# Graph attention layer with ELU, residual addition and layer normalisation

A Trainium2 kernel in raw Bass, and a series of changes to it. Each change is traced through the code, then its result is given.

The kernel handles 8192 nodes as eight groups of 1024 query nodes and, within a group, eight steps of eight 128-row key blocks. The prologue forms `v_all` and `r_all` from `x_t`, which aliases `wts`, then ScalarE turns adjacency slots into masks and VectorE builds weight tiles with one max-min instruction per key block. TensorE accumulates the weighted sums and the denominator into `acc[0]` and `acc[1]`, alternating by group. VectorE interleaves the epilogue of group g - 1 (division, ELU, residual, statistics, normalisation) with the weights of group g, while gpsimd loads `x_res` and stores `o` in two halves. Counting semaphores order all of it; most same-engine dependencies on VectorE go through `s_pre` in the prologue and `s_epi` in the epilogue.

## The reference

~~~python
import numpy as np
import jax
import jax.numpy as jnp
def _softmax(x, axis=-1):
    return jax.nn.softmax(x, axis=axis)
def _gelu(x):
    return jax.nn.gelu(x, approximate=True)
def _silu(x):
    return jax.nn.silu(x)
def _sigmoid(x):
    return jax.nn.sigmoid(x)
def _layernorm(x, axis=-1, eps=1e-5):
    m = jnp.mean(x, axis=axis, keepdims=True)
    v = jnp.var(x, axis=axis, keepdims=True)
    return (x - m) / jnp.sqrt(v + eps)
def _scatter_add(tgt, idx, src, axis=0):
    return tgt.at[idx].add(src)
def _segment_sum(src, seg, n):
    return jax.ops.segment_sum(src, seg, n)
kernel_name = 'mk_adj_resnorm_d1_adj_128_955b45'
def setup_inputs(seed: int = 0):
    np.random.seed(seed)
    _w = jnp.asarray
    def _rec_inputs():
        import jax
        import jax.numpy as jnp
        _gk = jax.random.key(seed)
        x = -0.000929 + 1 * jax.random.normal(jax.random.fold_in(_gk, 1), (8192, 128), jnp.float32)
        _w = (1.0 + jnp.arange(8192, dtype=jnp.float32)) ** -0.5
        _w = _w / _w.mean()
        _pij = jnp.clip(0.000976562 * _w[:, None] * _w[None, :], 0.0, 1.0)
        _a = jax.random.uniform(jax.random.fold_in(_gk, 2), (8192, 8192)) < _pij
        adj = _a.astype(jnp.int32)
        return x, adj
    x, adj = _rec_inputs()
    def _L0_gnn_setup():
        import jax, jax.numpy as jnp
        import numpy as np
        NEG_INF = -1000000000.0
        key = jax.random.key(seed)
        k1, k2, k3, k4 = jax.random.split(key, 4)
        N, Fin, Fout = (8192, 128, 128)
        h = jax.random.normal(k1, (N, Fin), dtype=jnp.float32)
        adj = jax.random.randint(k2, (N, N), 0, 2, dtype=jnp.int32)
        W = jax.random.normal(k3, (Fin, Fout), dtype=jnp.float32) * (1.0 / np.sqrt(Fin))
        a = jax.random.normal(k4, (2 * Fout,), dtype=jnp.float32) * (1.0 / np.sqrt(2 * Fout))
        return {'h': h, 'adj': adj, 'W': W, 'a': a}
    _L0_gnn_all = _L0_gnn_setup()
    _L0_gnn_in = {k: v for k, v in _L0_gnn_all.items() if k in ('W', 'a', )}
    del _L0_gnn_all
    return {
        "x": x,
        "adj": adj,
        "L0_gnn_W": _L0_gnn_in["W"],
        "L0_gnn_a": _L0_gnn_in["a"],
    }
def reference(x, adj, L0_gnn_W, L0_gnn_a):
    import jax
    import jax.numpy as jnp
    def _L0_gnn_ref(h, adj, W, a):
        import jax, jax.numpy as jnp
        import numpy as np
        NEG_INF = -1000000000.0
        Fout = W.shape[1]
        Wh = h @ W
        a1, a2 = (a[:Fout], a[Fout:])
        s_key = Wh @ a1
        s_qry = Wh @ a2
        e = jax.nn.leaky_relu(s_qry[:, None] + s_key[None, :], negative_slope=0.2)
        scores = jnp.where(adj > 0, e, jnp.float32(NEG_INF))
        attention = jax.nn.softmax(scores, axis=1)
        h_prime = attention @ Wh
        return jax.nn.elu(h_prime)
    x = _layernorm(x + _L0_gnn_ref(x, adj, L0_gnn_W, L0_gnn_a), axis=-1)
    return x
_drawn_inputs = setup_inputs
def setup_inputs(seed=0):
    import zlib
    import numpy as np
    out = dict(_drawn_inputs(seed))
    spreads = {}
    factors = {}
    for name, (base, spread) in spreads.items():
        noise = np.random.default_rng([zlib.crc32(name.encode()), seed]).standard_normal(out[name].shape)
        drawn = base * np.exp(spread * noise) if base else spread * noise
        out[name] = jnp.asarray(drawn.astype(out[name].dtype))
    for name, factor in factors.items():
        out[name] = (out[name] * factor).astype(out[name].dtype)
    return out
~~~

## The kernel

This version passes the check below.

~~~python
from contextlib import ExitStack
import concourse.bass as bass
from concourse import mybir
def build(nc, xT, x, adjT, W, WT, a, out):
    F32, BF16, I32 = mybir.dt.float32, mybir.dt.bfloat16, mybir.dt.int32
    ALU, ACT, AX = mybir.AluOpType, mybir.ActivationFunctionType, mybir.AxisListType
    P = 128
    N, D = x.shape
    GQ = 1024
    NG = N // GQ
    T = GQ // P
    NB = N // P
    BPC = 2
    SLOTS = 4
    BPS = BPC * SLOTS
    SPG = NB // BPS
    STEPS = NG * SPG
    E = D + 1
    QC = 512
    CPQ = 4
    QUARTERS = N // (QC * CPQ)
    KPP = QC // P
    SLOPE = 0.8
    OPEN = 2.0 ** 96
    LIMIT = 2.0 ** 95
    EPS = 1e-5
    ctx = ExitStack()
    with ctx:
        def sb(name, shape, dt=F32):
            return ctx.enter_context(nc.sbuf_tensor(name, shape, dt))
        def sem(name):
            return ctx.enter_context(nc.semaphore(name))
        w_ext = sb("w_ext", [P, E])
        w_t = sb("w_t", [P, D])
        a_t = sb("a_t", [P, 2])
        wa2 = sb("wa2", [P, P])
        r_all = sb("r_all", [P, N])
        v_all = sb("v_all", [P, NB, E])
        kcol = sb("kcol", [P, NB])
        bcol = sb("bcol", [P, NB])
        ucol = sb("ucol", [P, NB])
        kmax_p = sb("kmax_p", [P, 1])
        kmax = sb("kmax", [P, 1])
        rbias = sb("rbias", [P, 1])
        xsum_q = sb("xsum_q", [P, QUARTERS])
        xsum = sb("xsum", [P, 1])
        xmean = sb("xmean", [P, P])
        wh_mean = sb("wh_mean", [P, D])
        eps = sb("eps", [P, 1])
        adj = sb("adj", [P, SLOTS, BPC * GQ], I32)
        mask = sb("mask", [P, SLOTS, BPC * GQ], BF16)
        wts = sb("wts", [P, BPS, GQ])
        x_t = wts[:, :, :].rearrange("p b q -> p (b q)")
        x_res = sb("x_res", [P, 2, GQ])
        h = sb("h", [P, GQ])
        neg = sb("neg", [P, GQ])
        y = sb("y", [P, GQ])
        o = sb("o", [P, 2, GQ])
        den = sb("den", [P, T])
        lone = sb("lone", [P, T])
        rden = sb("rden", [P, T])
        stats = sb("stats", [P, T, 6])
        msum = sb("msum", [P, T])
        mdif = sb("mdif", [P, T])
        qsum = sb("qsum", [P, T])
        mean = sb("mean", [P, T])
        var = sb("var", [P, T])
        std = sb("std", [P, T])
        rstd = sb("rstd", [P, T])
        acc = [ctx.enter_context(nc.psum_tensor(f"acc{i}", [P, T, 256], F32)) for i in range(2)]
        s_w = sem("weights_loaded")
        s_xt = [sem(f"xT_loaded{i}") for i in range(QUARTERS)]
        s_adj = [sem(f"adj_loaded{i}") for i in range(SLOTS)]
        s_wa = sem("wa_in_psum")
        s_wext = sem("w_ext_ready")
        s_whp = sem("wh_piece_in_psum")
        s_qp = sem("q_piece_in_psum")
        s_whc = sem("wh_piece_copied")
        s_qc = sem("q_piece_copied")
        s_kp = sem("kmax_of_partitions")
        s_km = sem("kmax_ready")
        s_kc = sem("kprime_ready")
        s_bu = sem("b_and_u_ready")
        s_re = sem("r_exponential_ready")
        s_v = sem("v_scaled")
        s_xm = sem("xmean_ready")
        s_mp = sem("wh_mean_in_psum")
        s_pre = sem("vector_prologue_steps")
        s_mask = sem("masks_ready")
        s_wts = sem("weight_tiles_ready")
        s_used = sem("weight_tiles_used")
        s_epi = sem("vector_epilogue_steps")
        s_neg = sem("neg_ready")
        s_exp = sem("exp_ready")
        s_var = sem("variance_ready")
        s_std = sem("std_ready")
        s_xr = [sem(f"x_res_loaded{i}") for i in range(2)]
        s_o = sem("out_tile_ready")
        s_st = [sem(f"out_stored{i}") for i in range(2)]
        block = ctx.enter_context(nc.Block())
        @block.sync
        def _(sp):
            sp.dma_start(w_t[:, :], WT).then_inc(s_w, 16)
            sp.dma_start(a_t[:, :], a).then_inc(s_w, 16)
            sp.dma_start(w_ext[:, 0:D], W).then_inc(s_w, 16)
            for i in range(QUARTERS):
                n = N // QUARTERS
                sp.dma_start(x_t[:, i * n:(i + 1) * n], xT[:, i * n:(i + 1) * n]).then_inc(s_xt[i], 16)
            for c in range(SLOTS):
                sp.dma_start(adj[:, c, :], adjT[c, :, :]).then_inc(s_adj[c], 16)
            with sp.Fori(1, STEPS) as s:
                for c in range(SLOTS):
                    sp.wait_ge(s_mask, SLOTS * s + (c - SLOTS + 1))
                    sp.dma_start(adj[:, c, :], adjT[bass.ds(SLOTS * s + c, 1), :, :].rearrange("o p n -> (o p) n"))\
                        .then_inc(s_adj[c], 16)
        @block.gpsimd
        def _(pool):
            pool.wait_ge(s_kp, 1)
            nc.gpsimd.partition_all_reduce(kmax[:, :], kmax_p[:, :], P, bass.bass_isa.ReduceOp.max).then_inc(s_km, 1)
            pool.wait_ge(s_bu, 1)
            for s in range(SPG):
                v = v_all[:, s * BPS:(s + 1) * BPS, :]
                nc.gpsimd.tensor_tensor(v, v, bcol[:, s * BPS:(s + 1) * BPS].unsqueeze(2).to_broadcast([P, BPS, E]),
                                        ALU.mult).then_inc(s_v, 1)
            xg = x.rearrange("(g t p) d -> g p t d", t=T, p=P)
            og = out.rearrange("(g t p) d -> g p t d", t=T, p=P)
            def load(par, g):
                pool.dma_start(x_res[:, par, :].rearrange("p (t d) -> p t d", d=D),
                               xg[bass.ds(g, 1), :, :, :].rearrange("o p t d -> (o p) t d")).then_inc(s_xr[par], 16)
            def store(par, g):
                pool.wait_ge(s_o, g + 1)
                pool.dma_start(og[bass.ds(g, 1), :, :, :].rearrange("o p t d -> (o p) t d"),
                               o[:, par, :].rearrange("p (t d) -> p t d", d=D)).then_inc(s_st[par], 16)
            load(0, 0)
            load(1, 1)
            with pool.Fori(0, NG // 2 - 1) as gp:
                for par in range(2):
                    store(par, 2 * gp + par)
                    pool.wait_ge(s_var, 2 * gp + (par + 1))
                    load(par, 2 * gp + (par + 2))
            for par in range(2):
                store(par, NG - 2 + par)
            for par in range(2):
                pool.wait_ge(s_st[par], 16 * (NG // 2))
        @block.scalar
        def _(act):
            for n in range(QUARTERS * CPQ):
                act.wait_ge(s_qp, n + 1)
                nc.scalar.copy(r_all[:, n * QC:(n + 1) * QC], acc[1][:, 2 * (n % 4):2 * (n % 4) + 2, :]
                               .rearrange("p t c -> p (t c)")).then_inc(s_qc, 1)
            act.wait_ge(s_kc, 1)
            nc.scalar.activation(bcol[:, :], kcol[:, :], ACT.Exp)
            nc.scalar.activation(ucol[:, :], kcol[:, :], ACT.Exp, scale=-SLOPE).then_inc(s_bu, 1)
            act.wait_ge(s_qc, QUARTERS * CPQ)
            for i in range(SLOTS):
                r = r_all[:, i * (N // SLOTS):(i + 1) * (N // SLOTS)]
                nc.scalar.activation(r, r, ACT.Exp, bias=rbias[:, :], scale=SLOPE).then_inc(s_re, 1)
            def masks(s, first=False):
                for c in range(SLOTS):
                    act.wait_ge(s_adj[c], 16 * s + 16)
                    if not first:
                        act.wait_ge(s_wts, BPS * s + (BPC * (c + 1) - BPS))
                    nc.scalar.activation(mask[:, c, :], adj[:, c, :], ACT.Relu, scale=OPEN).then_inc(s_mask, 1)
            def exp_part(g):
                act.wait_ge(s_neg, g + 1)
                nc.scalar.activation(neg[:, :], neg[:, :], ACT.Exp).then_inc(s_exp, 1)
            def std_part(g):
                act.wait_ge(s_var, g + 1)
                nc.scalar.activation(std[:, :], var[:, :], ACT.Sqrt, bias=eps[:, :]).then_inc(s_std, 1)
            masks(0, first=True)
            with act.Fori(1, SPG) as s:
                masks(s)
            with act.Fori(1, NG) as g:
                for k in range(3):
                    masks(SPG * g + k)
                exp_part(g - 1)
                masks(SPG * g + 3)
                std_part(g - 1)
                with act.Fori(4, SPG) as k:
                    masks(SPG * g + k)
            exp_part(NG - 1)
            std_part(NG - 1)
        @block.vector
        def _(dve):
            steps = [0]
            def after(ins):
                steps[0] += 1
                ins.then_inc(s_pre, 1)
                dve.wait_ge(s_pre, steps[0])
            nc.vector.memset(eps[:, :], EPS)
            dve.wait_ge(s_w, 48)
            dve.wait_ge(s_wa, 1)
            nc.vector.tensor_copy(w_ext[:, D:E], acc[0][:, 0, 0:1])
            nc.vector.tensor_copy(wa2[:, :], acc[0][:, 0, 1:2].to_broadcast([P, P])).then_inc(s_wext, 1)
            for n in range(QUARTERS * CPQ):
                dve.wait_ge(s_whp, n + 1)
                nc.vector.tensor_copy(v_all[:, n * KPP:(n + 1) * KPP, :],
                                      acc[0][:, KPP * (n % 2):KPP * (n % 2) + KPP, 0:E]).then_inc(s_whc, 1)
                if n % CPQ == CPQ - 1:
                    i = n // CPQ
                    dve.wait_ge(s_xt[i], 16)
                    after(nc.vector.reduce_sum(xsum_q[:, i:i + 1], x_t[:, i * QC * CPQ:(i + 1) * QC * CPQ], AX.X))
            dve.wait_ge(s_whc, QUARTERS * CPQ)
            nc.vector.reduce_max(kmax_p[:, :], v_all[:, :, D], AX.X).then_inc(s_kp, 1)
            after(nc.vector.reduce_sum(xsum[:, :], xsum_q[:, :], AX.X))
            nc.vector.tensor_scalar(xmean[:, :], xsum[:, 0:1].to_broadcast([P, P]), 1.0 / N, None, ALU.mult)\
                .then_inc(s_xm, 1)
            dve.wait_ge(s_km, 1)
            nc.vector.tensor_scalar(rbias[:, :], kmax[:, :], SLOPE, None, ALU.mult)
            after(nc.vector.tensor_scalar(kcol[:, :], v_all[:, :, D], kmax[:, 0:1], None, ALU.subtract))
            nc.vector.memset(v_all[:, :, D:E], 1.0).then_inc(s_kc, 1)
            dve.wait_ge(s_bu, 1)
            nc.vector.tensor_scalar(ucol[:, :], ucol[:, :], LIMIT, None, ALU.min)
            for i in range(SLOTS):
                r = r_all[:, i * (N // SLOTS):(i + 1) * (N // SLOTS)]
                dve.wait_ge(s_re, i + 1)
                nc.vector.tensor_scalar(r, r, LIMIT, None, ALU.min)
            dve.wait_ge(s_mp, 1)
            after(nc.vector.tensor_copy(wh_mean[:, :], acc[1][:, 0, 0:D]))
            def weights(g, k, first=False):
                s = SPG * g + k
                for b in range(BPS):
                    if b % BPC == 0:
                        dve.wait_ge(s_mask, SLOTS * s + (b // BPC + 1))
                    if not first:
                        dve.wait_ge(s_used, BPS * s + (b - BPS + 1))
                    nc.vector.scalar_tensor_tensor(
                        out=wts[:, b, :], in0=r_all[:, bass.ds(g * GQ, GQ)], scalar=ucol[:, bass.ds(k * BPS + b, 1)],
                        in1=mask[:, b // BPC, (b % BPC) * GQ:(b % BPC + 1) * GQ], op0=ALU.max, op1=ALU.min,
                    ).then_inc(s_wts, 1)
            EPI = 11
            def chain(g, n, ins):
                ins.then_inc(s_epi, 1)
                dve.wait_ge(s_epi, EPI * g + n)
            def tiles(ap):
                return ap.rearrange("p (t d) -> p t d", d=D)
            def wide(ap):
                return ap.unsqueeze(2).to_broadcast([P, T, D])
            def attend(g, par):
                A = acc[par]
                dve.wait_ge(s_used, NB * g + NB)
                chain(g, 1, nc.vector.tensor_scalar(lone[:, :], A[:, :, D], 0.0, None, ALU.is_equal))
                chain(g, 2, nc.vector.tensor_tensor(den[:, :], A[:, :, D], lone[:, :], ALU.add))
                chain(g, 3, nc.vector.reciprocal(rden[:, :], den[:, :]))
                nc.vector.tensor_tensor(tiles(y[:, :]), wh_mean[:, :].unsqueeze(1).to_broadcast([P, T, D]),
                                        wide(lone[:, :]), ALU.mult)
                ins = nc.vector.tensor_tensor(tiles(h[:, :]), A[:, :, 0:D], wide(rden[:, :]), ALU.mult)
                chain(g, 4, ins)
                chain(g, 5, nc.vector.tensor_tensor(h[:, :], h[:, :], y[:, :], ALU.add))
                nc.vector.tensor_scalar(neg[:, :], h[:, :], 0.0, None, ALU.min).then_inc(s_neg, 1)
            def residual(g, par, turn):
                dve.wait_ge(s_exp, g + 1)
                chain(g, 6, nc.vector.scalar_tensor_tensor(out=y[:, :], in0=h[:, :], scalar=0.0, in1=neg[:, :],
                                                           op0=ALU.max, op1=ALU.add))
                dve.wait_ge(s_xr[par], 16 * turn + 16)
                ins = nc.vector.scalar_tensor_tensor(out=y[:, :], in0=y[:, :], scalar=-1.0, in1=x_res[:, par, :],
                                                     op0=ALU.add, op1=ALU.add)
                chain(g, 7, ins)
                for t in range(T):
                    last = nc.vector.bn_stats(stats[:, t, :], y[:, t * D:(t + 1) * D])
                chain(g, 8, last)
                m_e, m_o, q_e, q_o = (stats[:, :, i] for i in (1, 4, 2, 5))
                nc.vector.tensor_tensor(msum[:, :], m_e, m_o, ALU.add)
                nc.vector.tensor_tensor(mdif[:, :], m_e, m_o, ALU.subtract)
                chain(g, 9, nc.vector.tensor_tensor(qsum[:, :], q_e, q_o, ALU.add))
                nc.vector.tensor_scalar(mean[:, :], msum[:, :], 0.5, None, ALU.mult)
                chain(g, 10, nc.vector.scalar_tensor_tensor(out=mdif[:, :], in0=mdif[:, :], scalar=0.25,
                                                            in1=mdif[:, :], op0=ALU.mult, op1=ALU.mult))
                nc.vector.scalar_tensor_tensor(out=var[:, :], in0=qsum[:, :], scalar=1.0 / D, in1=mdif[:, :],
                                               op0=ALU.mult, op1=ALU.add).then_inc(s_var, 1)
            def normalise(g, par, turn):
                dve.wait_ge(s_std, g + 1)
                chain(g, 11, nc.vector.reciprocal(rstd[:, :], std[:, :]))
                dve.wait_ge(s_st[par], 16 * turn)
                for t in range(T):
                    last = nc.vector.tensor_scalar(o[:, par, t * D:(t + 1) * D], y[:, t * D:(t + 1) * D],
                                                   mean[:, t:t + 1], rstd[:, t:t + 1], ALU.subtract, ALU.mult)
                last.then_inc(s_o, 1)
            def group(g, par, turn):
                weights(g, 0)
                weights(g, 1)
                attend(g - 1, par)
                weights(g, 2)
                residual(g - 1, par, turn)
                weights(g, 3)
                normalise(g - 1, par, turn)
                with dve.Fori(4, SPG) as k:
                    weights(g, k)
            weights(0, 0, first=True)
            with dve.Fori(1, SPG) as k:
                weights(0, k)
            with dve.Fori(0, NG // 2 - 1) as gp:
                group(2 * gp + 1, 0, gp)
                group(2 * gp + 2, 1, gp)
            group(NG - 1, 0, NG // 2 - 1)
            attend(NG - 1, 1)
            residual(NG - 1, 1, NG // 2 - 1)
            normalise(NG - 1, 1, NG // 2 - 1)
        @block.tensor
        def _(pe):
            pe.wait_ge(s_w, 48)
            nc.tensor.matmul(acc[0][:, 0, 0:2], w_t[:, :], a_t[:, :], start=True, stop=True).then_inc(s_wa, 1)
            pe.wait_ge(s_wext, 1)
            for n in range(QUARTERS * CPQ):
                if n % CPQ == 0:
                    pe.wait_ge(s_xt[n // CPQ], 16)
                if n >= 2:
                    pe.wait_ge(s_whc, n - 1)
                for b in range(KPP):
                    c = (n * KPP + b) * P
                    last = nc.tensor.matmul(acc[0][:, KPP * (n % 2) + b, 0:E], x_t[:, c:c + P], w_ext[:, :],
                                            start=True, stop=True)
                last.then_inc(s_whp, 1)
                if n >= 4:
                    pe.wait_ge(s_qc, n - 3)
                nc.tensor.matmul(acc[1][:, 2 * (n % 4):2 * (n % 4) + 2, :].rearrange("p t c -> p (t c)"), wa2[:, :],
                                 x_t[:, n * QC:(n + 1) * QC], start=True, stop=True).then_inc(s_qp, 1)
            pe.wait_ge(s_xm, 1)
            pe.wait_ge(s_qc, QUARTERS * CPQ)
            nc.tensor.matmul(acc[1][:, 0, 0:D], xmean[:, :], w_ext[:, 0:D], start=True, stop=True).then_inc(s_mp, 1)
            def products(g, par, k, begin=False, end=False):
                s = SPG * g + k
                for b in range(BPS):
                    pe.wait_ge(s_wts, BPS * s + (b + 1))
                    for t in range(T):
                        last = nc.tensor.matmul(acc[par][:, t, 0:E], wts[:, b, t * P:(t + 1) * P],
                                                v_all[:, bass.ds(BPS * k + b, 1), :].rearrange("p o e -> p (o e)"),
                                                start=begin and b == 0 and t % 2 == 0,
                                                stop=end and b == BPS - 1, skip_group_check=True)
                    last.then_inc(s_used, 1)
            def group(g, par):
                products(g, par, 0, begin=True)
                with pe.Fori(1, SPG - 1) as k:
                    products(g, par, k)
                products(g, par, SPG - 1, end=True)
            pe.wait_ge(s_v, 1)
            products(0, 0, 0, begin=True)
            with pe.Fori(1, SPG - 1) as k:
                pe.wait_ge(s_v, k + 1)
                products(0, 0, k)
            pe.wait_ge(s_v, SPG)
            products(0, 0, SPG - 1, end=True)
            group(1, 1)
            with pe.Fori(1, NG // 2) as gp:
                for par in range(2):
                    pe.wait_ge(s_neg, 2 * gp + (par - 1))
                    group(2 * gp + par, par)
def kernel(x, adj, L0_gnn_W, L0_gnn_a):
    import numpy as np
    import concourse.bacc as bacc
    from concourse.bass_utils import run_bass_kernel_spmd
    x, adj, W, a = (np.asarray(v) for v in (x, adj, L0_gnn_W, L0_gnn_a))
    n, d = x.shape
    P, GQ, BPC = 128, 1024, 2
    adjT = adj.T.reshape(n // P // BPC, BPC, P, n // GQ, GQ).transpose(3, 0, 2, 1, 4)
    arrays = {
        "xT": np.ascontiguousarray(x.T),
        "x": np.ascontiguousarray(x),
        "adjT": np.ascontiguousarray(adjT).reshape(-1, P, BPC * GQ),
        "W": np.ascontiguousarray(W),
        "WT": np.ascontiguousarray(W.T),
        "a": np.ascontiguousarray(a.reshape(2, d).T),
    }
    nc = bacc.Bacc("TRN2", target_bir_lowering=False, num_devices=1)
    args = [nc.dram_tensor(k, v.shape, mybir.dt.from_np(v.dtype), kind="ExternalInput").ap()
            for k, v in arrays.items()]
    out = nc.dram_tensor("out", (n, d), mybir.dt.float32, kind="ExternalOutput").ap()
    build(nc, *args, out)
    return run_bass_kernel_spmd(nc, [arrays], core_ids=[0]).results[0]["out"]
~~~

## The check

Each version is built for the chip and then run in the instruction-level simulator with its race detector on. The run must end, and the outputs must be finite and agree with the reference within bounds. A version can fail by a data race (a PSUM bank conflict among them), a semaphore race, a deadlock, NaN or inf, wrong values, a read of memory that it has not written, or a refusal by the build. The simulator fills memory that was never written with NaN and refuses most reads of bytes that still belong to an earlier tile.

## Change 1, to the kernel above

~~~diff
--- before.py
+++ after.py
@@ -60,11 +60,7 @@
         lone = sb("lone", [P, T])
         rden = sb("rden", [P, T])
         stats = sb("stats", [P, T, 6])
-        msum = sb("msum", [P, T])
-        mdif = sb("mdif", [P, T])
-        qsum = sb("qsum", [P, T])
-        mean = sb("mean", [P, T])
-        var = sb("var", [P, T])
+        mv = sb("mv", [P, T, 2])
         std = sb("std", [P, T])
         rstd = sb("rstd", [P, T])
         acc = [ctx.enter_context(nc.psum_tensor(f"acc{i}", [P, T, 256], F32)) for i in range(2)]
@@ -166,7 +162,7 @@
                 nc.scalar.activation(neg[:, :], neg[:, :], ACT.Exp).then_inc(s_exp, 1)
             def std_part(g):
                 act.wait_ge(s_var, g + 1)
-                nc.scalar.activation(std[:, :], var[:, :], ACT.Sqrt, bias=eps[:, :]).then_inc(s_std, 1)
+                nc.scalar.activation(std[:, :], mv[:, :, 1], ACT.Sqrt, bias=eps[:, :]).then_inc(s_std, 1)
             masks(0, first=True)
             with act.Fori(1, SPG) as s:
                 masks(s)
@@ -228,7 +224,7 @@
                         out=wts[:, b, :], in0=r_all[:, bass.ds(g * GQ, GQ)], scalar=ucol[:, bass.ds(k * BPS + b, 1)],
                         in1=mask[:, b // BPC, (b % BPC) * GQ:(b % BPC + 1) * GQ], op0=ALU.max, op1=ALU.min,
                     ).then_inc(s_wts, 1)
-            EPI = 11
+            EPI = 9
             def chain(g, n, ins):
                 ins.then_inc(s_epi, 1)
                 dve.wait_ge(s_epi, EPI * g + n)
@@ -259,22 +255,17 @@
                 for t in range(T):
                     last = nc.vector.bn_stats(stats[:, t, :], y[:, t * D:(t + 1) * D])
                 chain(g, 8, last)
-                m_e, m_o, q_e, q_o = (stats[:, :, i] for i in (1, 4, 2, 5))
-                nc.vector.tensor_tensor(msum[:, :], m_e, m_o, ALU.add)
-                nc.vector.tensor_tensor(mdif[:, :], m_e, m_o, ALU.subtract)
-                chain(g, 9, nc.vector.tensor_tensor(qsum[:, :], q_e, q_o, ALU.add))
-                nc.vector.tensor_scalar(mean[:, :], msum[:, :], 0.5, None, ALU.mult)
-                chain(g, 10, nc.vector.scalar_tensor_tensor(out=mdif[:, :], in0=mdif[:, :], scalar=0.25,
-                                                            in1=mdif[:, :], op0=ALU.mult, op1=ALU.mult))
-                nc.vector.scalar_tensor_tensor(out=var[:, :], in0=qsum[:, :], scalar=1.0 / D, in1=mdif[:, :],
-                                               op0=ALU.mult, op1=ALU.add).then_inc(s_var, 1)
+                dve.nop()
+                for t in range(T):
+                    last = nc.vector.bn_aggr(mv[:, t, :], stats[:, t, :])
+                last.then_inc(s_var, 1)
             def normalise(g, par, turn):
                 dve.wait_ge(s_std, g + 1)
-                chain(g, 11, nc.vector.reciprocal(rstd[:, :], std[:, :]))
+                chain(g, 9, nc.vector.reciprocal(rstd[:, :], std[:, :]))
                 dve.wait_ge(s_st[par], 16 * turn)
                 for t in range(T):
                     last = nc.vector.tensor_scalar(o[:, par, t * D:(t + 1) * D], y[:, t * D:(t + 1) * D],
-                                                   mean[:, t:t + 1], rstd[:, t:t + 1], ALU.subtract, ALU.mult)
+                                                   mv[:, t, 0:1], rstd[:, t:t + 1], ALU.subtract, ALU.mult)
                 last.then_inc(s_o, 1)
             def group(g, par, turn):
                 weights(g, 0)
~~~

The change replaces the hand-written combination of the `bn_stats` fields with `bn_aggr` into a new buffer `mv`, reads mean and variance from it, and sets `EPI` to 9. Two things are to be checked: whether `s_epi` rises by exactly `EPI` per group with each `chain` waiting for its own count, and whether every access to `mv` by both engines is ordered by `s_var` and `s_std`.

The `chain` calls carry n = 1 to 5 in `attend`, 6 to 8 in `residual` and 9 in `normalise`, each adding 1 to `s_epi`. These three functions run for one g before `attend` of g + 1, so group g starts at 9g, and the wait for `EPI * g + n` passes only when the n-th instruction itself has completed. The eighth wait separates the eight `bn_stats` writes from the `bn_aggr` reads.

Eight `bn_aggr` instructions write `mv`, and the one at t = 7 carries `last.then_inc(s_var, 1)`. The Trainium skill's PSUM page states that VectorE's queue is strict FIFO, so count g + 1 covers all eight. ScalarE passes `act.wait_ge(s_var, g + 1)` before it reads `mv[:, :, 1]`. VectorE reads `mv[:, t, 0:1]` after `dve.wait_ge(s_std, g + 1)`, a count that ScalarE adds after that read.

That same wait precedes the `bn_aggr` of g + 1, so ScalarE has finished before the overwrite. VectorE's own reads are separated from it by eight further `s_epi` waits. Every access to `mv` is ordered.

Verdict: it passes the check.

Result: the version passed the check.

## Change 2, to the kernel above

~~~diff
--- before.py
+++ after.py
@@ -268,15 +268,16 @@
                                                             in1=mdif[:, :], op0=ALU.mult, op1=ALU.mult))
                 nc.vector.scalar_tensor_tensor(out=var[:, :], in0=qsum[:, :], scalar=1.0 / D, in1=mdif[:, :],
                                                op0=ALU.mult, op1=ALU.add).then_inc(s_var, 1)
-            def normalise(g, par, turn):
+            def normalise(g, par, turn, first=False):
                 dve.wait_ge(s_std, g + 1)
                 chain(g, 11, nc.vector.reciprocal(rstd[:, :], std[:, :]))
-                dve.wait_ge(s_st[par], 16 * turn)
+                if not first:
+                    dve.wait_ge(s_st[par], 16 * turn)
                 for t in range(T):
                     last = nc.vector.tensor_scalar(o[:, par, t * D:(t + 1) * D], y[:, t * D:(t + 1) * D],
                                                    mean[:, t:t + 1], rstd[:, t:t + 1], ALU.subtract, ALU.mult)
                 last.then_inc(s_o, 1)
-            def group(g, par, turn):
+            def group(g, par, turn, first=False):
                 weights(g, 0)
                 weights(g, 1)
                 attend(g - 1, par)
@@ -289,7 +290,9 @@
             weights(0, 0, first=True)
             with dve.Fori(1, SPG) as k:
                 weights(0, k)
-            with dve.Fori(0, NG // 2 - 1) as gp:
+            group(1, 0, 0, first=True)
+            group(2, 1, 0, first=True)
+            with dve.Fori(1, NG // 2 - 1) as gp:
                 group(2 * gp + 1, 0, gp)
                 group(2 * gp + 2, 1, gp)
             group(NG - 1, 0, NG // 2 - 1)
~~~

The change adds a `first` parameter to the vector engine's `normalise` and `group`, puts the `s_st` wait under it, and moves two `group` calls ahead of the loop. Two things are to be checked: whether the calls together cover each group once with the right `par` and `turn`, and whether every overwrite of `o[:, par, :]` follows completion of the earlier store from that half.

`NG // 2 - 1` is 3, so the loop now runs gp = 1 and 2. The calls are `group(1, 0, 0, first=True)`, `group(2, 1, 0, first=True)`, then (3, 0, 1), (4, 1, 1), (5, 0, 2), (6, 1, 2) from the loop, and (7, 0, 3) after it. Each finishes group g - 1, so groups 0 to 6 get par 0, 1, 0, 1, 0, 1, 0 and turns 0, 0, 1, 1, 2, 2, 3; the closing lines finish group 7 with par 1, turn 3. Each group occurs once, in rising order, as the `s_epi` counts require.

The body of `group` still calls `normalise(g - 1, par, turn)`, so `first` stays `False` there and `dve.wait_ge(s_st[par], 16 * turn)` is issued on every call. At turn 0 its threshold is 0, and the half about to be written has not been stored from yet.

At turn 1 to 3 the half has `turn` earlier stores, each adding 16. The next store of that half waits on `s_o`, raised after this overwrite, so only earlier stores can supply the count. Reaching `16 * turn` means the previous one is complete.

Verdict: it passes the check.

Result: the version passed the check.

## Change 3, on top of change 1

~~~diff
--- before.py
+++ after.py
@@ -195,7 +195,7 @@
                 if n % CPQ == CPQ - 1:
                     i = n // CPQ
                     dve.wait_ge(s_xt[i], 16)
-                    after(nc.vector.reduce_sum(xsum_q[:, i:i + 1], x_t[:, i * QC * CPQ:(i + 1) * QC * CPQ], AX.X))
+                    nc.vector.reduce_sum(xsum_q[:, i:i + 1], x_t[:, i * QC * CPQ:(i + 1) * QC * CPQ], AX.X)
             dve.wait_ge(s_whc, QUARTERS * CPQ)
             nc.vector.reduce_max(kmax_p[:, :], v_all[:, :, D], AX.X).then_inc(s_kp, 1)
             after(nc.vector.reduce_sum(xsum[:, :], xsum_q[:, :], AX.X))
~~~

The change takes the four `reduce_sum` instructions that fill `xsum_q` out of `after`, so they neither increment `s_pre` nor are followed by a wait on it. Two things are to be checked: whether all columns of `xsum_q` are written before the reduction into `xsum` reads them, and whether the reads of `x_t` end before `weights` overwrites `wts`.

Column i of `xsum_q` is written at n = 3, 7, 11 and 15, each time after that n's `tensor_copy` into `v_all`. The next wait that VectorE makes on its own work is `dve.wait_ge(s_whc, QUARTERS * CPQ)`, for 16. The sixteenth increment belongs to the copy at n = 15, which stands ahead of the fourth `reduce_sum`. With a strict FIFO queue that count covers columns 0 to 2 and says nothing of column 3.

`reduce_max` then raises `s_kp`, on which VectorE does not wait, and `reduce_sum(xsum[:, :], xsum_q[:, :], AX.X)` reads all four columns. No semaphore wait between the write of column 3 and this read covers that write. The Trainium skill's VectorE page says the DRAIN does not make a same-engine read-after-write safe; in the cases it measured one intervening op removes the stale read, and `reduce_max` intervenes here, so it is the detector's rule that is broken, and a wrong result on the chip is not shown.

The reads of `x_t` do end in time: the `s_pre` wait after `xsum` follows the four reductions, and `dve.wait_ge(s_mp, 1)` follows TensorE's matmuls, both ahead of `weights`. The unordered read of `xsum_q` remains a data race.

Verdict: it fails with a data race.

Result: the version failed with a data race.

~~~text
RaceCondition: Single-core race (core 0)
READ(xsum_q) without proper synchronization with prior op WRITE(xsum_q) which is DVE instruction #23, but this READ is only synchronized with DVE instructions through #22.
Prior Instruction I-447 : DVE TensorReduce wait:S[xT_loaded3]>=16 out=[dt.float32@xsum_q_set+3:[[4, 128], [1, 1]]] in=[dt.float32@wts_set+6144:[[8192, 128], [1, 2048]]] op=AluOpType.add axis=AxisListType.X 
Current Instruction I-450 : DVE TensorReduce out=[dt.float32@xsum_set:[[1, 128], [1, 1]]] in=[dt.float32@xsum_q_set:[[4, 128], [1, 4]]] op=AluOpType.add axis=AxisListType.X  update:S[vector_prologue_steps]++1
~~~
